# A change to a kernel

A Trainium2 kernel in raw Bass. Each change is traced through the code before it is run; then its result is given, and at the end why.

## The inputs

From the reference program:

~~~python
kernel_name = 'mk_vit_tower_d1_tok_img1024_r4_37e685'
~~~

The reference program's inputs, by name, type and shape:

~~~text
x: float32 [64, 3, 96, 96]
L0_tok_W: float32 [256, 768]
L0_tok_b: float32 [256]
L0_tok_cls_token: float32 [1, 1, 256]
L0_tok_pos_enc: float32 [1, 37, 256]
L0_attn_time_mix_k: float32 [256]
L0_attn_time_mix_v: float32 [256]
L0_attn_time_mix_r: float32 [256]
L0_attn_time_decay: float32 [256]
L0_attn_time_first: float32 [256]
L0_attn_Wk: float32 [256, 256]
L0_attn_Wv: float32 [256, 256]
L0_attn_Wr: float32 [256, 256]
L0_attn_Wo: float32 [256, 256]
L0_attn_ln_w: float32 [256]
L0_attn_ln_b: float32 [256]
L0_ffn_w_gate: float32 [704, 256]
L0_ffn_w_up: float32 [704, 256]
L0_ffn_w_down: float32 [256, 704]
~~~

## The kernel

This version passes the check below. Parts that the changes do not touch are left out, as marked.

~~~python
from contextlib import ExitStack
import concourse.bass as bass
from concourse import mybir
F32 = mybir.dt.float32
I32 = mybir.dt.int32
BF16 = mybir.dt.bfloat16
ALU = mybir.AluOpType
ACT = mybir.ActivationFunctionType
AX = mybir.AxisListType
P = 128
IMAGES, CH, SIDE, PATCH = 64, 3, 96, 16
NP = SIDE // PATCH
T = NP * NP + 1
C = 256
KC = C // P
FEAT = CH * PATCH * PATCH
FC = FEAT // P
INNER = 704
IC = -(-INNER // P)
IL = INNER - (IC - 1) * P
BLK = 16
XB, HB = C // BLK, INNER // BLK
GI = 17
GROUPS = -(-IMAGES // GI)
LAST = GROUPS - 1
GI_LAST = IMAGES - LAST * GI
GT = GI * T
GT_LAST = GI_LAST * T
HALF = -(-GI // 2) * T
TILES = -(-GT // P)
PIECES = [(0, 256), (256, 256), (512, 192)]
NPC = len(PIECES)
EPS = 1e-5
BELOW_ONE = 1.0 - 2.0 ** -22
MAGIC = float(2 ** 22)
B_BANKS, A_BANKS = 5, 3
GU_JOBS = 2 * KC * 2
DN_JOBS = 4
B_PRE = GU_JOBS + DN_JOBS
QUADS = [(0, 0), (1, 0), (0, 1), (1, 1)]
def is_first(grp):
    return isinstance(grp, int) and grp == 0
def is_last(grp):
    return isinstance(grp, int) and grp == LAST
def tokens(grp):
    return GT_LAST if is_last(grp) else GT
def tiles(grp):
    return -(-tokens(grp) // P)
def tile(grp, j):
    return min(P, tokens(grp) - P * j)
def halves(grp):
    images = tokens(grp) // T
    cut = -(-images // 2) * T
    return (0, cut), (cut, tokens(grp))
def a_order(n):
    order = [("em", i) for i in range(4)] + [("zt", i) for i in range(3)]
    order += ([("em", 4)] if n > 4 else []) + [("zt", i) for i in range(3, n)]
    order += [(kind, q) for q in range(3) for kind in "rkv"] + [("wo", 0), ("wo", 1)]
    return order + [(kind, 3) for kind in "rkv"] + [("wo", i) for i in range(2, n)]
def b_order(n):
    order = [("xt", 0)]
    for j in range(n + 1):
        order += [("gu", j, p) for p in range(NPC)] if j < n else []
        order += [("ht", j - 1, 0), ("ht", j - 1, 1), ("dn", j - 1)] if j >= 1 else []
        order += [("xt", j + 1)] if j + 1 < n else []
    return order
A_JOBS, B_JOBS = len(a_order(TILES)), len(b_order(TILES))
assert A_JOBS % A_BANKS == 0 and B_JOBS % B_BANKS == 0
def build(nc, patches, patches_last, w_embed, vectors, w_mix, b, cls_token, pos_enc, w_gate, w_up, w_down, out):
    out_v = out.rearrange("i t c -> (i t) c")
    ctx = ExitStack()
    with ctx:
        def sb(name, shape, dt=F32):
            return ctx.enter_context(nc.sbuf_tensor(name, shape, dt))
        def sem(name):
            return ctx.enter_context(nc.semaphore(name))
# ... lines 77 to 109 left out
        rkv = sb("rkv", [P, KC, GT])
        h2 = sb("h2", [P, TILES, C])
# ... lines 112 to 132 left out
        banks = [ctx.enter_context(nc.psum_tensor(f"bank{i}", [P, 512], F32)) for i in range(8)]
        full = [sem(f"bank_full{i}") for i in range(8)]
        free = [sem(f"bank_free{i}") for i in range(8)]
# ... lines 136 to 162 left out
        s_xq = sem("x_quant_step")
        s_xdq = sem("x_dequantised")
        s_xdqt = sem("x_on_channels")
        s_silu = sem("silu_ready")
        s_hq = sem("h_quant_step")
        s_hdq = sem("h_dequantised")
        s_hdqt = sem("h_on_channels")
        s_out = sem("result_stored")
        def a_bank(grp, kind, i):
            n = a_order(tiles(grp)).index((kind, i))
            return B_BANKS + n % A_BANKS, grp * (A_JOBS // A_BANKS) + n // A_BANKS
        def b_bank(grp, *job):
            n = B_PRE + b_order(tiles(grp)).index(job)
            return n % B_BANKS, grp * (B_JOBS // B_BANKS) + n // B_BANKS
        def b_pre(n):
            return n % B_BANKS, n // B_BANKS
        CREDIT = TILES
        WQ_STEPS = 9
        XQ_STEPS = 8
        PAIRS = -(-TILES // 2)
        HQ_STEPS = 8
        KV_STEPS = 2
# ... lines 185 to 188 left out
        def _(sp):
            def load_patches(grp):
                src = patches_last if is_last(grp) else patches[bass.ds(grp, 1), :, :, :].rearrange("o p c n -> p (o c) n")
                sp.dma_start(patch_t[:, :, 0:tokens(grp)], src).then_inc(s_x, 16)
            def store(grp, *js):
                for j in js:
                    bank, used = b_bank(grp, "dn", j)
                    sp.wait_ge(free[bank], used + 1)
                    sp.dma_start(out_v[bass.ds(grp * GT + j * P, tile(grp, j)), :],
                                 res[0:tile(grp, j), j, :]).then_inc(s_out, 16)
# ... lines 199 to 208 left out
            load_ffn(1, w_up)
            sp.dma_start(att_t[:, :, :, :], w_mix).then_inc(s_att, 16)
            sp.dma_start(dn_nat[:, :, :], w_down.rearrange("(d p) n -> p d n", p=P)).then_inc(s_dn, 16)
            def next_patches(grp, done):
                bank, used = a_bank(done, "em", tiles(done) - 1)
                sp.wait_ge(full[bank], used + 1)
                load_patches(grp)
            next_patches(1, 0)
            with sp.Fori(0, LAST - 2) as g:
                store(g, 0, 1)
                next_patches(g + 2, g + 1)
                store(g, *range(2, TILES))
            store(LAST - 2, 0, 1)
            next_patches(LAST, LAST - 1)
            store(LAST - 2, *range(2, TILES))
            store(LAST - 1, *range(TILES))
            store(LAST, *range(tiles(LAST)))
            sp.wait_ge(s_out, 16 * (CREDIT + TILES * LAST + tiles(LAST)))
        @block.gpsimd
        def _(pool):
            nc.gpsimd.memset(ident[:, :], 0.0).then_inc(s_const, 1)
            nc.gpsimd.memset(onehot[:, :], 0.0).then_inc(s_const, 1)
            pool.wait_ge(s_const, 2)
            nc.gpsimd.affine_select(out=ident[:, :], in_=ident[:, :], compare_op=ALU.not_equal, fill=1.0,
# ... lines 233 to 241 left out
            def small(out, in0, in1, op, step):
                nc.gpsimd.tensor_tensor(out, in0, in1, op).then_inc(step, 1)
            def ln1_small(grp, j):
                n = tile(grp, j)
                base = (grp * TILES + j) * LN1_STEPS
                neg, one = cst[0:n, 2:3], cst[0:n, 3:4]
                pool.wait_ge(s_bn1, 3 * (grp * TILES + j) + 3)
                small(ln1[0:n, j, 0:2], var1[0:n, j, :], cst[0:n, 0:2], ALU.pow, s_ln1)
                small(ln1[0:n, j, 2:3], mv1[0:n, j, 0:1], neg, ALU.mult, s_ln1)
                pool.wait_ge(s_ln1, base + 2)
                small(ln1[0:n, j, 3:5], ln1[0:n, j, 0:2], ln1[0:n, j, 2:3].broadcast_to([n, 2]), ALU.mult, s_ln1)
                small(ln1[0:n, j, 5:6], ln1[0:n, j, 0:1], one, ALU.add, s_ln1)
            def ln3_small(grp, j):
                n = tile(grp, j)
                pool.wait_ge(s_bn3, 3 * (grp * TILES + j) + 3)
                base = (grp * TILES + j) * LN3_STEPS
                small(ln3[0:n, j, 1:2], ln3[0:n, j, 0:1], cst[0:n, 0:1], ALU.pow, s_ln3)
                small(ln3[0:n, j, 2:3], mv3[0:n, j, 0:1], cst[0:n, 2:3], ALU.mult, s_ln3)
                pool.wait_ge(s_ln3, base + 2)
                small(ln3[0:n, j, 3:4], ln3[0:n, j, 1:2], ln3[0:n, j, 2:3], ALU.mult, s_ln3)
            def blocks(ap):
                return ap.rearrange("p (k e) -> p k e", e=BLK)
            def x_dequant(grp, j):
                n = tile(grp, j)
                pool.wait_ge(s_xq, (grp * PAIRS + j // 2 + 1) * XQ_STEPS)
                nc.gpsimd.tensor_tensor(blocks(x_dq[0:n, j, :]), blocks(x_q[0:n, j, :]),
                                        x_sc[0:n, j, :].unsqueeze(2).broadcast_to([n, XB, BLK]),
                                        ALU.mult).then_inc(s_xdq, 1)
            def h_dequant(grp, j):
                n = tile(grp, j)
                pool.wait_ge(s_hq, (grp * TILES + j + 1) * HQ_STEPS)
                nc.gpsimd.tensor_tensor(blocks(h_dq[0:n, j % 2, :]), blocks(h_q[0:n, j % 2, :]),
                                        h_sc[0:n, j, :].unsqueeze(2).broadcast_to([n, HB, BLK]),
                                        ALU.mult).then_inc(s_hdq, 1)
            def phase(a, b):
                for j in range(-1, TILES):
                    if b is not None and 0 <= j < tiles(b):
                        h_dequant(b, j)
                    if a is not None:
                        for i in {-1: (0,), 0: (1, 2), 1: (3,), 2: (4,)}.get(j, ()):
                            if i < tiles(a):
                                ln1_small(a, i)
                    if b is not None and j in (0, 2):
                        for i in range(j + 2, min(j + 4, tiles(b))):
                            x_dequant(b, i)
                if a is not None:
                    ln3_small(a, 0)
                    ln3_small(a, 1)
                    x_dequant(a, 0)
                    x_dequant(a, 1)
                    for j in range(2, tiles(a)):
                        ln3_small(a, j)
            phase(0, None)
            with pool.Fori(0, LAST - 1) as g:
                phase(g + 1, g)
            phase(LAST, LAST - 1)
            phase(None, LAST)
        @block.scalar
        def _(act):
            act.dma_start(vec[:, :, :], vectors).then_inc(s_vec, 16)
            act.dma_start(pos[:, :], pos_enc[0, :, :]).then_inc(s_par, 16)
# ... lines 303 to 305 left out
            for part in range(3):
                act.dma_start(pos_rows[part * T:(part + 1) * T, :], pos_part[:, part, :]).then_inc(s_pos3, 16)
            def norm(grp, j):
                n = tile(grp, j)
                bank, used = a_bank(grp, "em", j)
                act.wait_ge(s_ln1, (grp * TILES + j + 1) * LN1_STEPS)
                nc.scalar.activation(z[0:n, j, :], banks[bank][0:n, 0:C], ACT.Identity,
                                     scale=ln1[0:n, j, 1:2], bias=ln1[0:n, j, 4:5]).then_inc(s_z, 1)
                nc.scalar.activation(hu[0:n, j, :], banks[bank][0:n, 0:C], ACT.Identity,
                                     scale=ln1[0:n, j, 5:6], bias=ln1[0:n, j, 3:4]).then_inc(free[bank], 1)
            def affine(grp, j):
                n = tile(grp, j)
                bank, used = a_bank(grp, "zt", j)
                act.wait_ge(full[bank], used + 1)
                nc.scalar.activation(xt[:, 0, j * P:j * P + n], banks[bank][:, 0:n], ACT.Identity,
                                     scale=vec[:, 3, 0:1], bias=vec[:, 4, 0:1]).then_inc(s_xt, 1)
                nc.scalar.activation(xt[:, 1, j * P:j * P + n], banks[bank][:, P:P + n], ACT.Identity,
                                     scale=vec[:, 3, 1:2], bias=vec[:, 4, 1:2]).then_inc(free[bank], 1)
            def own_parts(grp, hf):
                lo, hi = halves(grp)[hf]
                bank, used = a_bank(grp, "zt", min(-(-hi // P), tiles(grp)) - 1)
                act.wait_ge(free[bank], used + 1)
                for m in (2, 0, 1):
                    for k in range(KC):
                        nc.scalar.activation(mixed[:, m, k, lo:hi], xt[:, k, lo:hi], ACT.Copy,
                                             scale=vec[:, m, k:k + 1]).then_inc(s_mix, 1)
            def receptance(grp, i):
                d, hf = QUADS[i]
                lo, hi = halves(grp)[hf]
                bank, used = a_bank(grp, "r", i)
                act.wait_ge(full[bank], used + 1)
                nc.scalar.activation(r_sb[:, d, lo:hi], banks[bank][:, 0:hi - lo], ACT.Tanh,
                                     scale=0.5).then_inc(free[bank], 1)
            def x_norm(grp, j):
                n = tile(grp, j)
                act.wait_ge(s_ln3, (grp * TILES + j + 1) * LN3_STEPS)
                nc.scalar.activation(u2[0:n, j, :], h2[0:n, j, :], ACT.Identity,
                                     scale=ln3[0:n, j, 1:2], bias=ln3[0:n, j, 3:4]).then_inc(s_u2, 1)
            def x_out(grp, j):
                n = tile(grp, j)
                bank, used = b_bank(grp, "xt", j)
                act.wait_ge(full[bank], used + 1)
                nc.scalar.activation(x_dqt[:, j, :, 0:n],
                                     banks[bank][:, 0:KC * P].rearrange("p (k n) -> p k n", k=KC)[:, :, 0:n],
                                     ACT.Copy).then_inc(free[bank], 1)
            def silus(grp, j):
                n = tile(grp, j)
                if not (isinstance(grp, int) and grp == 0 and j == 0):
                    before = (grp, j - 1) if j else (grp - 1, tiles(grp - 1) - 1)
                    bank, used = b_bank(before[0], "gu", before[1], NPC - 1)
                    act.wait_ge(free[bank], used + 1)
                for p, (c0, cn) in enumerate(PIECES):
                    bank, used = b_bank(grp, "gu", j, p)
                    act.wait_ge(full[bank], used + 1)
                    nc.scalar.activation(silu[0:n, c0:c0 + cn], banks[bank][0:n, 0:cn], ACT.Silu).then_inc(s_silu, 1)
            def h_out(grp, j):
                n = tile(grp, j)
                for half in range(2):
# ... lines 364 to 366 left out
                    if half == 0:
                        nc.scalar.activation(h_dqt[:, j % 2, 0:3, 0:n], src[:, :, 0:n], ACT.Copy).then_inc(free[bank], 1)
                    else:
                        nc.scalar.activation(h_dqt[:, j % 2, 3:5, 0:n], src[:, 0:2, 0:n], ACT.Copy).then_inc(s_hdqt, 1)
                        nc.scalar.activation(h_dqt[0:IL, j % 2, 5, 0:n], src[0:IL, 2, 0:n], ACT.Copy).then_inc(free[bank], 1)
            def ffn_weights():
                n = 0
                for m in range(2):
                    for k in range(KC):
                        for lo, hi in ((0, 384), (384, INNER)):
                            bank, used = b_pre(n)
                            act.wait_ge(full[bank], used + 1)
                            parts = []
                            for c0, cn in PIECES:
                                s, e = max(lo, c0), min(hi, c0 + cn)
                                if s < e:
                                    parts.append((2 * c0 + m * cn + s - c0, s - lo, e - s))
                            for i, (d0, s0, w) in enumerate(parts):
                                ins = nc.scalar.activation(gu_t[:, k, d0:d0 + w], banks[bank][:, s0:s0 + w], ACT.Copy)
                                ins.then_inc(free[bank] if i == len(parts) - 1 else s_wt, 1)
                            n += 1
                for c0, c1 in ((0, 2), (2, 4), (4, 5), (5, 6)):
                    bank, used = b_pre(n)
                    act.wait_ge(full[bank], used + 1)
                    rows = IL if c1 == IC else P
                    nc.scalar.activation(dn_t[0:rows, c0:c1, :].rearrange("p c n -> p (c n)"),
                                         banks[bank][0:rows, 0:(c1 - c0) * C], ACT.Copy).then_inc(free[bank], 1)
                    n += 1
            def phase(a, b):
                if b is not None:
                    x_out(b, 0)
                if a is not None:
                    norm(a, 0)
                for j in range(TILES + 1):
                    if b is not None and j < tiles(b):
                        silus(b, j)
                    if a is not None:
                        if j == 3:
                            if tiles(a) > 4:
                                affine(a, 4)
                            receptance(a, 0)
                        if j == 4:
                            receptance(a, 2)
                    if b is not None:
                        if 1 <= j <= tiles(b):
                            h_out(b, j - 1)
                        if j + 1 < tiles(b):
                            x_out(b, j + 1)
                    if a is not None:
                        if j == 0:
                            norm(a, 1)
                            norm(a, 2)
                        if j == 1:
                            norm(a, 3)
                            affine(a, 0)
                            affine(a, 1)
                            affine(a, 2)
                            own_parts(a, 0)
                        if j == 2:
                            if tiles(a) > 4:
                                norm(a, 4)
                            affine(a, 3)
                        if j == 3:
                            own_parts(a, 1)
                            receptance(a, 1)
                        if j == 4:
                            x_norm(a, 0)
                            x_norm(a, 1)
                            receptance(a, 3)
                if a is not None:
                    for j in range(2, tiles(a)):
                        x_norm(a, j)
                if b is None:
                    ffn_weights()
            act.wait_ge(s_vec, 16)
            nc.scalar.activation(decay_sg[:, :], vec[:, 5, :], ACT.Sigmoid).then_inc(s_act, 1)
            nc.scalar.activation(first_e[:, :], vec[:, 6, :], ACT.Exp).then_inc(s_act, 1)
            phase(0, None)
            with act.Fori(0, LAST - 1) as g:
                phase(g + 1, g)
            phase(LAST, LAST - 1)
            phase(None, LAST)
        @block.vector
        def _(dve):
            dve.wait_ge(s_par, 48)
            nc.vector.tensor_tensor(pos[:, :], pos[:, :], pos_add[:, :], ALU.add).then_inc(s_pos, 1)
            left = pos[:, :]
# ... lines 454 to 471 left out
            def blocks(ap):
                return ap.rearrange("p (k e) -> p k e", e=BLK)
# ... lines 474 to 497 left out
            def weight_quant(i):
                m, u = divmod(i, 4)
                if m < 2:
                    dve.wait_ge(s_gu[m], 32)
                    i0, i1 = ((0, 2), (2, 4), (4, 5), (5, 6))[u]
                    n, nb = (IL if u == 3 else P), (i1 - i0) * XB
                    src = gu_nat[0:n, m, i0:i1, :].rearrange("p i c -> p (i c)")
                else:
                    dve.wait_ge(s_dn, 16)
                    n, nb = P, HB
                    src = dn_nat[:, u, :]
                w = nb * BLK
                base = i * WQ_STEPS
                if i:
                    dve.wait_ge(s_wq, base)
                grid(src, n, nb, w_sc[0:n, 0:nb], s_wq, base)
                grid_end(n, nb, w_q[0:n, 0:w], s_wq, base)
                dve.wait_ge(s_wq, base + 8)
                nc.vector.tensor_tensor(blocks(src), blocks(w_q[0:n, 0:w]),
                                        w_sc[0:n, 0:nb].unsqueeze(2).broadcast_to([n, nb, BLK]),
                                        ALU.mult).then_inc(s_wq, 1)
            def stats1_(grp, j):
                n = tile(grp, j)
                bank, used = a_bank(grp, "em", j)
                dve.wait_ge(full[bank], used + 1)
                nc.vector.bn_stats(stats1[0:n, j, :], banks[bank][0:n, 0:C]).then_inc(s_bn1, 1)
                base = 3 * (grp * TILES + j)
                dve.wait_ge(s_bn1, base + 1)
                nc.vector.memset(mark[:, :], 0.0)
                nc.vector.bn_aggr(mv1[0:n, j, :], stats1[0:n, j, :]).then_inc(s_bn1, 1)
                dve.wait_ge(s_bn1, base + 2)
                nc.vector.scalar_tensor_tensor(var1[0:n, j, :], cst[0:n, 4:6], mv1[0:n, j, 1:2], cst[0:n, 6:8],
                                               ALU.mult, ALU.add).then_inc(s_bn1, 1)
            def mix(grp, hf):
                lo, hi = halves(grp)[hf]
                for i, m in enumerate((2, 0, 1)):
                    for k in range(KC):
                        dve.wait_ge(s_mix, grp * 12 + hf * 6 + i * KC + k + 1)
                        own = mixed[:, m, k, lo:hi].rearrange("p (i t) -> p i t", t=T)[:, :, 1:T]
                        prev = xt[:, k, lo:hi].rearrange("p (i t) -> p i t", t=T)[:, :, 0:T - 1]
                        nc.vector.scalar_tensor_tensor(own, prev, one_minus[:, m, k:k + 1], own,
                                                       ALU.mult, ALU.add).then_inc(s_mixed, 1)
            def kv(grp, i):
                d, hf = QUADS[i]
                lo, hi = halves(grp)[hf]
                kb, ku = a_bank(grp, "k", i)
                vb, vu = a_bank(grp, "v", i)
                rb, ru = a_bank(grp, "r", i)
                base = (grp * 4 + i) * KV_STEPS
                w = hi - lo
                K, V = banks[kb][:, 0:w], banks[vb][:, 0:w]
                dve.wait_ge(full[kb], ku + 1)
                nc.vector.tensor_tensor_scan(s_sb[:, 0:w], decay_t[:, d, 0:w], K, 0.0,
                                             ALU.mult, ALU.add).then_inc(s_kv, 1)
                dve.wait_ge(s_kv, base + 1)
                nc.vector.scalar_tensor_tensor(sk_sb[:, 0:w], s_sb[:, 0:w], first_e[:, d:d + 1], K,
                                               ALU.mult, ALU.add).then_inc(free[kb], 1)
                dve.wait_ge(free[kb], ku + 1)
                dve.wait_ge(full[vb], vu + 1)
                nc.vector.scalar_tensor_tensor(skv_sb[:, 0:w], sk_sb[:, 0:w], 0.5, V,
                                               ALU.mult, ALU.mult).then_inc(free[vb], 1)
                dve.wait_ge(free[vb], vu + 1)
                dve.wait_ge(free[rb], ru + 1)
                nc.vector.scalar_tensor_tensor(rkv[:, d, lo:hi], r_sb[:, d, lo:hi], 1.0, skv_sb[:, 0:w],
                                               ALU.add, ALU.mult).then_inc(s_kv, 1)
            def add_mixing(grp, j):
                n = tile(grp, j)
                bank, used = a_bank(grp, "wo", j)
                base = 3 * (grp * TILES + j)
                hb, hu_ = a_bank(grp, "em", j)
                dve.wait_ge(free[hb], hu_ + 1)
                dve.wait_ge(full[bank], used + 1)
                nc.vector.tensor_tensor(h2[0:n, j, :], banks[bank][0:n, 0:C], hu[0:n, j, :], ALU.add).then_inc(free[bank], 1)
                dve.wait_ge(free[bank], used + 1)
                nc.vector.bn_stats(stats3[0:n, j, :], h2[0:n, j, :]).then_inc(s_bn3, 1)
                dve.wait_ge(s_bn3, base + 1)
                nc.vector.memset(mark[:, :], 0.0)
                nc.vector.bn_aggr(mv3[0:n, j, :], stats3[0:n, j, :]).then_inc(s_bn3, 1)
                dve.wait_ge(s_bn3, base + 2)
                nc.vector.tensor_scalar(ln3[0:n, j, 0:1], mv3[0:n, j, 1:2], EPS, None, ALU.add).then_inc(s_bn3, 1)
            def x_quant(grp, pair):
                j0 = 2 * pair
                k = min(2, tiles(grp) - j0)
                n = P if k == 2 else tile(grp, j0)
                base = (grp * PAIRS + pair) * XQ_STEPS
                dve.wait_ge(s_u2, grp * TILES + j0 + k)
                grid(u2[0:n, j0:j0 + k, :].rearrange("p j c -> p (j c)"), n, k * XB,
                     x_sc[0:n, j0:j0 + k, :].rearrange("p j b -> p (j b)"), s_xq, base)
                grid_end(n, k * XB, x_q[0:n, j0:j0 + k, :].rearrange("p j c -> p (j c)"), s_xq, base)
                dve.wait_ge(s_xq, base + 8)
            def hidden(grp, j):
                n = tile(grp, j)
                for p, (c0, cn) in enumerate(PIECES):
                    bank, used = b_bank(grp, "gu", j, p)
                    dve.wait_ge(s_silu, NPC * (grp * TILES + j) + p + 1)
                    nc.vector.tensor_tensor(hid[0:n, c0:c0 + cn], banks[bank][0:n, cn:2 * cn],
                                            silu[0:n, c0:c0 + cn], ALU.mult).then_inc(free[bank], 1)
                dve.wait_ge(free[bank], used + 1)
            def h_quant(grp, j):
                n = tile(grp, j)
                base = (grp * TILES + j) * HQ_STEPS
                grid(hid[0:n, :], n, HB, h_sc[0:n, j, :], s_hq, base)
                grid_end(n, HB, h_q[0:n, j % 2, :], s_hq, base)
                dve.wait_ge(s_hq, base + 8)
            def result(grp, j):
                n = tile(grp, j)
                bank, used = b_bank(grp, "dn", j)
                if j == 0:
                    dve.wait_ge(s_out, (grp + 1) * (16 * TILES))
                dve.wait_ge(full[bank], used + 1)
                nc.vector.tensor_tensor(res[0:n, j, :], banks[bank][0:n, 0:C], h2[0:n, j, :], ALU.add).then_inc(free[bank], 1)
            WEIGHT_PARTS = (1, 3, 4, 6, 8, 10, 10)
            def phase(a, b):
                if a is not None:
                    stats1_(a, 0)
                for j in range(TILES + 1):
                    if a is not None:
                        if j == 2:
                            mix(a, 0)
                        if j == 4:
                            kv(a, 1)
                    if b is not None and j < tiles(b):
                        hidden(b, j)
                        h_quant(b, j)
                    if a is not None:
                        for i in {0: (1, 2), 1: (3,), 2: (4,)}.get(j, ()):
                            if i < tiles(a):
                                stats1_(a, i)
                        if j == 3:
                            kv(a, 0)
                        if j == 4:
                            kv(a, 2)
                    if b is not None:
                        if j in (0, 2) and j + 2 < tiles(b):
                            x_quant(b, j // 2 + 1)
                        if 1 <= j <= tiles(b) and j < TILES:
                            result(b, j - 1)
                    if a is not None:
                        if j == 3:
                            mix(a, 1)
                        if j == 4:
                            add_mixing(a, 0)
                            add_mixing(a, 1)
                            kv(a, 3)
                            x_quant(a, 0)
                    if b is None:
                        for i in range(WEIGHT_PARTS[j], WEIGHT_PARTS[j + 1]):
                            weight_quant(i)
                if b is not None and tiles(b) == TILES:
                    result(b, TILES - 1)
                if a is not None:
                    for j in range(2, tiles(a)):
                        add_mixing(a, j)
            weight_quant(0)
            phase(0, None)
            with dve.Fori(0, LAST - 1) as g:
                phase(g + 1, g)
            phase(LAST, LAST - 1)
            phase(None, LAST)
        @block.tensor
        def _(pe):
            def take(job):
                bank, used = job
                if not (isinstance(used, int) and used == 0):
                    pe.wait_ge(free[bank], used)
                return banks[bank], full[bank]
            def embed(grp, j):
                n = tile(grp, j)
                if j == 0:
                    if is_first(grp):
                        pe.wait_ge(s_const, 14)
                        pe.wait_ge(s_pos3, 48)
                        pe.wait_ge(s_w, 16)
                    else:
                        pe.wait_ge(s_x, grp * 16)
                if is_first(grp):
                    pe.wait_ge(s_x0[j], 16)
                ps, done = take(a_bank(grp, "em", j))
                nc.tensor.matmul(ps[0:n, 0:C], onehot[:, j * P:j * P + n], pos_rows[:, :], start=True, stop=False)
                for c in range(FC):
                    last = nc.tensor.matmul(ps[0:n, 0:C], patch_t[:, c, j * P:j * P + n], w_t[:, c, :],
                                            start=False, stop=(c == FC - 1))
                last.then_inc(done, 1)
            def z_turn(grp, j):
                n = tile(grp, j)
                pe.wait_ge(s_z, grp * TILES + j + 1)
                ps, done = take(a_bank(grp, "zt", j))
                for k in range(KC):
                    last = nc.tensor.transpose(ps[:, k * P:k * P + n], z[0:n, j, k * P:(k + 1) * P], ident[0:n, 0:n])
                last.then_inc(done, 1)
            def project(grp, i):
                d, hf = QUADS[i]
                lo, hi = halves(grp)[hf]
                for n, (kind, m) in enumerate((("r", 2), ("k", 0), ("v", 1))):
                    pe.wait_ge(s_mixed, grp * 12 + hf * 6 + KC * (n + 1))
                    ps, done = take(a_bank(grp, kind, i))
                    for k in range(KC):
                        last = nc.tensor.matmul(ps[:, 0:hi - lo], att_t[:, m, k, d * P:(d + 1) * P],
                                                mixed[:, m, k, lo:hi], start=(k == 0), stop=(k == KC - 1))
                    last.then_inc(done, 1)
            def mix_out(grp, j):
                n = tile(grp, j)
                need = 2 if j * P + n <= halves(grp)[0][1] else 4
                pe.wait_ge(s_kv, (grp * 4 + need) * KV_STEPS)
                ps, done = take(a_bank(grp, "wo", j))
                for k in range(KC):
                    last = nc.tensor.matmul(ps[0:n, 0:C], rkv[:, k, j * P:j * P + n], att_t[:, 3, k, :],
                                            start=(k == 0), stop=(k == KC - 1))
                last.then_inc(done, 1)
            def x_turn(grp, j):
                n = tile(grp, j)
                pe.wait_ge(s_xdq, grp * TILES + j + 1)
                ps, done = take(b_bank(grp, "xt", j))
                for k in range(KC):
                    last = nc.tensor.transpose(ps[:, k * P:k * P + n], x_dq[0:n, j, k * P:(k + 1) * P], ident[0:n, 0:n])
                last.then_inc(done, 1)
            def gate_up(grp, j):
                n = tile(grp, j)
                bank, used = b_bank(grp, "xt", j)
                pe.wait_ge(free[bank], used + 1)
                for p, (c0, cn) in enumerate(PIECES):
                    ps, done = take(b_bank(grp, "gu", j, p))
                    for k in range(KC):
                        last = nc.tensor.matmul(ps[0:n, 0:2 * cn], x_dqt[:, j, k, 0:n], gu_t[:, k, 2 * c0:2 * (c0 + cn)],
                                                start=(k == 0), stop=(k == KC - 1))
                    last.then_inc(done, 1)
            def h_turn(grp, j):
                n = tile(grp, j)
                pe.wait_ge(s_hdq, grp * TILES + j + 1)
                for half in range(2):
                    ps, done = take(b_bank(grp, "ht", j, half))
                    for k in range(3):
                        c = 3 * half + k
                        rows = IL if c == IC - 1 else P
                        last = nc.tensor.transpose(ps[0:rows, k * P:k * P + n], h_dq[0:n, j % 2, c * P:c * P + rows],
                                                   ident[0:n, 0:n])
                    last.then_inc(done, 1)
            def down(grp, j):
                n = tile(grp, j)
                for half in range(2):
                    bank, used = b_bank(grp, "ht", j, half)
                    pe.wait_ge(free[bank], used + 1)
                ps, done = take(b_bank(grp, "dn", j))
                for c in range(IC):
                    rows = IL if c == IC - 1 else P
                    last = nc.tensor.matmul(ps[0:n, 0:C], h_dqt[0:rows, j % 2, c, 0:n], dn_t[0:rows, c, :],
                                            start=(c == 0), stop=(c == IC - 1))
                last.then_inc(done, 1)
            def ffn_weights():
                n = 0
                for m in range(2):
                    pe.wait_ge(s_wq, (4 * m + 4) * WQ_STEPS)
                    for k in range(KC):
                        for i0, i1 in ((0, 3), (3, IC)):
                            ps, done = take(b_pre(n))
                            for i in range(i0, i1):
                                rows = IL if i == IC - 1 else P
                                last = nc.tensor.transpose(ps[:, (i - i0) * P:(i - i0) * P + rows],
                                                           gu_nat[0:rows, m, i, k * P:(k + 1) * P],
                                                           ident[0:rows, 0:rows])
                            last.then_inc(done, 1)
                            n += 1
                pe.wait_ge(s_wq, 10 * WQ_STEPS)
                for c0, c1 in ((0, 2), (2, 4), (4, 5), (5, 6)):
                    ps, done = take(b_pre(n))
                    for c in range(c0, c1):
                        rows = IL if c == IC - 1 else P
                        for d in range(KC):
                            last = nc.tensor.transpose(ps[0:rows, (c - c0) * C + d * P:(c - c0) * C + (d + 1) * P],
                                                       dn_nat[:, d, c * P:c * P + rows], ident[:, :])
                    last.then_inc(done, 1)
                    n += 1
            def phase(a, b):
                if b is not None:
                    x_turn(b, 0)
                if a is not None:
                    embed(a, 0)
                for j in range(TILES + 1):
                    if b is not None and j < tiles(b):
                        gate_up(b, j)
                    if a is not None:
                        if j == 1:
                            embed(a, 3)
                        if j == 2 and tiles(a) > 4:
                            embed(a, 4)
                        if j == 3:
                            if tiles(a) > 4:
                                z_turn(a, 4)
                            if b is None:
                                pe.wait_ge(s_att, 16)
                            project(a, 0)
                        if j == 4:
                            project(a, 2)
                    if b is not None:
                        if 1 <= j <= tiles(b):
                            h_turn(b, j - 1)
                            down(b, j - 1)
                        if j + 1 < tiles(b):
                            x_turn(b, j + 1)
                    if a is not None:
                        if j == 0:
                            embed(a, 1)
                            embed(a, 2)
                        if j == 1:
                            for i in range(3):
                                z_turn(a, i)
                        if j == 2:
                            z_turn(a, 3)
                        if j == 3:
                            project(a, 1)
                        if j == 4:
                            mix_out(a, 0)
                            mix_out(a, 1)
                            project(a, 3)
                if a is not None:
                    for j in range(2, tiles(a)):
                        mix_out(a, j)
                    if b is None:
                        ffn_weights()
            phase(0, None)
            with pe.Fori(0, LAST - 1) as g:
                phase(g + 1, g)
            phase(LAST, LAST - 1)
            phase(None, LAST)
def _layout(inputs):
    import numpy as np
    def on_contraction(w):
        return w.T.reshape(-1, P, w.shape[0]).transpose(1, 0, 2)
# ... lines 826 to 841 left out
def kernel(**inputs):
# ... lines 843 to 848 left out
    for name, a in _layout({k: _np.asarray(v) for k, v in inputs.items()}).items():
        a = _np.ascontiguousarray(a)
        arrays[f"in_{name}"] = a
        args.append(nc.dram_tensor(f"in_{name}", a.shape, _mybir.dt.from_np(a.dtype), kind="ExternalInput").ap())
    out = nc.dram_tensor("out", (64, 37, 256), _mybir.dt.float32, kind="ExternalOutput").ap()
# ... lines 854 to 857 left out
~~~

## The check

Each version is built for the chip and then run in the instruction-level simulator with its race detector on. The run must end, and the outputs must be finite and agree with the reference within bounds. A version can fail by a data race, a semaphore race, a deadlock, NaN or inf, wrong values, a read of memory that it has not written, or a refusal by the build. The simulator fills memory that was never written with NaN and refuses most reads of bytes that still belong to an earlier tile.

## Change 1, to the kernel above

~~~diff
--- before.py
+++ after.py
@@ -52,11 +52,12 @@
     images = tokens(grp) // T
     cut = -(-images // 2) * T
     return (0, cut), (cut, tokens(grp))
-def a_order(n):
-    order = [("em", i) for i in range(4)] + [("zt", i) for i in range(3)]
-    order += ([("em", 4)] if n > 4 else []) + [("zt", i) for i in range(3, n)]
+def a_order(last=False):
+    order = [("em", 2), ("em", 3)] + [("zt", i) for i in range(3)]
+    order += ([] if last else [("em", 4)]) + [("zt", 3)] + ([] if last else [("zt", 4)])
     order += [(kind, q) for q in range(3) for kind in "rkv"] + [("wo", 0), ("wo", 1)]
-    return order + [(kind, 3) for kind in "rkv"] + [("wo", i) for i in range(2, n)]
+    order += [(kind, 3) for kind in "rkv"] + ([] if last else [("em", 0)]) + [("wo", 2), ("wo", 3)]
+    return order + ([] if last else [("wo", 4), ("em", 1)])
 def b_order(n):
     order = [("xt", 0)]
     for j in range(n + 1):
@@ -64,7 +65,7 @@
         order += [("ht", j - 1, 0), ("ht", j - 1, 1), ("dn", j - 1)] if j >= 1 else []
         order += [("xt", j + 1)] if j + 1 < n else []
     return order
-A_JOBS, B_JOBS = len(a_order(TILES)), len(b_order(TILES))
+A_JOBS, B_JOBS = len(a_order()), len(b_order(TILES))
 assert A_JOBS % A_BANKS == 0 and B_JOBS % B_BANKS == 0
 def build(nc, patches, patches_last, w_embed, vectors, w_mix, b, cls_token, pos_enc, w_gate, w_up, w_down, out):
     out_v = out.rearrange("i t c -> (i t) c")
@@ -169,7 +170,12 @@
         s_hdqt = sem("h_on_channels")
         s_out = sem("result_stored")
         def a_bank(grp, kind, i):
-            n = a_order(tiles(grp)).index((kind, i))
+            if kind == "em" and i < 2:
+                if is_first(grp):
+                    return B_BANKS + i, 0
+                grp, n = grp - 1, a_order().index((kind, i)) + 2
+            else:
+                n = a_order(is_last(grp)).index((kind, i)) + 2
             return B_BANKS + n % A_BANKS, grp * (A_JOBS // A_BANKS) + n // A_BANKS
         def b_bank(grp, *job):
             n = B_PRE + b_order(tiles(grp)).index(job)
@@ -215,12 +221,12 @@
                 load_patches(grp)
             next_patches(1, 0)
             with sp.Fori(0, LAST - 2) as g:
-                store(g, 0, 1)
+                store(g, 0)
                 next_patches(g + 2, g + 1)
-                store(g, *range(2, TILES))
-            store(LAST - 2, 0, 1)
+                store(g, *range(1, TILES))
+            store(LAST - 2, 0)
             next_patches(LAST, LAST - 1)
-            store(LAST - 2, *range(2, TILES))
+            store(LAST - 2, *range(1, TILES))
             store(LAST - 1, *range(TILES))
             store(LAST, *range(tiles(LAST)))
             sp.wait_ge(s_out, 16 * (CREDIT + TILES * LAST + tiles(LAST)))
@@ -274,23 +280,31 @@
                                         h_sc[0:n, j, :].unsqueeze(2).broadcast_to([n, HB, BLK]),
                                         ALU.mult).then_inc(s_hdq, 1)
             def phase(a, b):
-                for j in range(-1, TILES):
-                    if b is not None and 0 <= j < tiles(b):
+                after = None if a is None or is_last(a) else a + 1
+                for j in range(TILES + 1):
+                    if b is not None and j < tiles(b):
                         h_dequant(b, j)
                     if a is not None:
-                        for i in {-1: (0,), 0: (1, 2), 1: (3,), 2: (4,)}.get(j, ()):
+                        for i in {0: (2, 3), 1: (4,)}.get(j, ()):
                             if i < tiles(a):
                                 ln1_small(a, i)
-                    if b is not None and j in (0, 2):
-                        for i in range(j + 2, min(j + 4, tiles(b))):
+                        if j == 4:
+                            ln3_small(a, 0)
+                            ln3_small(a, 1)
+                            x_dequant(a, 0)
+                            x_dequant(a, 1)
+                            if after is not None:
+                                ln1_small(after, 0)
+                        if j == 5:
+                            for i in range(2, tiles(a)):
+                                ln3_small(a, i)
+                            if after is not None:
+                                ln1_small(after, 1)
+                    if b is not None and j < 2:
+                        for i in range(2 * j + 2, min(2 * j + 4, tiles(b))):
                             x_dequant(b, i)
-                if a is not None:
-                    ln3_small(a, 0)
-                    ln3_small(a, 1)
-                    x_dequant(a, 0)
-                    x_dequant(a, 1)
-                    for j in range(2, tiles(a)):
-                        ln3_small(a, j)
+            ln1_small(0, 0)
+            ln1_small(0, 1)
             phase(0, None)
             with pool.Fori(0, LAST - 1) as g:
                 phase(g + 1, g)
@@ -393,20 +407,23 @@
                                          banks[bank][0:rows, 0:(c1 - c0) * C], ACT.Copy).then_inc(free[bank], 1)
                     n += 1
             def phase(a, b):
-                if b is not None:
-                    x_out(b, 0)
-                if a is not None:
-                    norm(a, 0)
+                after = None if a is None or is_last(a) else a + 1
                 for j in range(TILES + 1):
                     if b is not None and j < tiles(b):
                         silus(b, j)
                     if a is not None:
-                        if j == 3:
+                        if j == 1:
+                            affine(a, 0)
+                            affine(a, 1)
+                            affine(a, 2)
+                        if j == 2:
+                            affine(a, 3)
                             if tiles(a) > 4:
                                 affine(a, 4)
-                            receptance(a, 0)
-                        if j == 4:
-                            receptance(a, 2)
+                        if j in (3, 4):
+                            receptance(a, 1 if j == 3 else 3)
+                        if j == 5:
+                            x_norm(a, 2)
                     if b is not None:
                         if 1 <= j <= tiles(b):
                             h_out(b, j - 1)
@@ -414,33 +431,37 @@
                             x_out(b, j + 1)
                     if a is not None:
                         if j == 0:
-                            norm(a, 1)
                             norm(a, 2)
+                            norm(a, 3)
                         if j == 1:
-                            norm(a, 3)
-                            affine(a, 0)
-                            affine(a, 1)
-                            affine(a, 2)
                             own_parts(a, 0)
-                        if j == 2:
                             if tiles(a) > 4:
                                 norm(a, 4)
-                            affine(a, 3)
+                        if j == 2:
+                            receptance(a, 0)
+                            own_parts(a, 1)
                         if j == 3:
-                            own_parts(a, 1)
-                            receptance(a, 1)
+                            receptance(a, 2)
                         if j == 4:
                             x_norm(a, 0)
                             x_norm(a, 1)
-                            receptance(a, 3)
-                if a is not None:
-                    for j in range(2, tiles(a)):
-                        x_norm(a, j)
-                if b is None:
-                    ffn_weights()
+                            if after is not None:
+                                norm(after, 0)
+                        if j == 5:
+                            if b is not None:
+                                x_out(a, 0)
+                            for i in range(3, tiles(a)):
+                                x_norm(a, i)
+                            if after is not None:
+                                norm(after, 1)
+                            if b is None:
+                                ffn_weights()
+                                x_out(a, 0)
             act.wait_ge(s_vec, 16)
             nc.scalar.activation(decay_sg[:, :], vec[:, 5, :], ACT.Sigmoid).then_inc(s_act, 1)
             nc.scalar.activation(first_e[:, :], vec[:, 6, :], ACT.Exp).then_inc(s_act, 1)
+            norm(0, 0)
+            norm(0, 1)
             phase(0, None)
             with act.Fori(0, LAST - 1) as g:
                 phase(g + 1, g)
@@ -566,6 +587,9 @@
                 base = 3 * (grp * TILES + j)
                 hb, hu_ = a_bank(grp, "em", j)
                 dve.wait_ge(free[hb], hu_ + 1)
+                if j == TILES - 1 and not is_first(grp):
+                    rb, ru = b_bank(grp - 1, "dn", j)
+                    dve.wait_ge(free[rb], ru + 1)
                 dve.wait_ge(full[bank], used + 1)
                 nc.vector.tensor_tensor(h2[0:n, j, :], banks[bank][0:n, 0:C], hu[0:n, j, :], ALU.add).then_inc(free[bank], 1)
                 dve.wait_ge(free[bank], used + 1)
@@ -606,49 +630,58 @@
                     dve.wait_ge(s_out, (grp + 1) * (16 * TILES))
                 dve.wait_ge(full[bank], used + 1)
                 nc.vector.tensor_tensor(res[0:n, j, :], banks[bank][0:n, 0:C], h2[0:n, j, :], ALU.add).then_inc(free[bank], 1)
-            WEIGHT_PARTS = (1, 3, 4, 6, 8, 10, 10)
+            WEIGHT_PARTS = (3, 4, 5, 6, 8, 9, 10)
             def phase(a, b):
-                if a is not None:
-                    stats1_(a, 0)
+                after = None if a is None or is_last(a) else a + 1
                 for j in range(TILES + 1):
-                    if a is not None:
-                        if j == 2:
-                            mix(a, 0)
-                        if j == 4:
-                            kv(a, 1)
                     if b is not None and j < tiles(b):
                         hidden(b, j)
                         h_quant(b, j)
                     if a is not None:
-                        for i in {0: (1, 2), 1: (3,), 2: (4,)}.get(j, ()):
-                            if i < tiles(a):
-                                stats1_(a, i)
+                        if j == 0:
+                            stats1_(a, 2)
+                            stats1_(a, 3)
+                        if j == 1 and tiles(a) > 4:
+                            stats1_(a, 4)
+                        if j == 2:
+                            kv(a, 0)
                         if j == 3:
-                            kv(a, 0)
+                            kv(a, 1)
                         if j == 4:
-                            kv(a, 2)
+                            kv(a, 3)
+                        if j == 5:
+                            add_mixing(a, 2)
+                            add_mixing(a, 3)
+                            if after is not None:
+                                stats1_(after, 1)
                     if b is not None:
-                        if j in (0, 2) and j + 2 < tiles(b):
-                            x_quant(b, j // 2 + 1)
-                        if 1 <= j <= tiles(b) and j < TILES:
+                        if j < 2 and 2 * j + 2 < tiles(b):
+                            x_quant(b, j + 1)
+                        if 1 <= j <= tiles(b):
                             result(b, j - 1)
                     if a is not None:
+                        if j == 1:
+                            mix(a, 0)
+                        if j == 2:
+                            mix(a, 1)
                         if j == 3:
-                            mix(a, 1)
-                        if j == 4:
+                            kv(a, 2)
                             add_mixing(a, 0)
                             add_mixing(a, 1)
-                            kv(a, 3)
+                        if j == 4:
                             x_quant(a, 0)
+                        if j == 4 and after is not None:
+                            stats1_(after, 0)
+                        if j == 5 and tiles(a) > 4:
+                            add_mixing(a, 4)
                     if b is None:
                         for i in range(WEIGHT_PARTS[j], WEIGHT_PARTS[j + 1]):
                             weight_quant(i)
-                if b is not None and tiles(b) == TILES:
-                    result(b, TILES - 1)
-                if a is not None:
-                    for j in range(2, tiles(a)):
-                        add_mixing(a, j)
             weight_quant(0)
+            stats1_(0, 0)
+            stats1_(0, 1)
+            for i in range(1, WEIGHT_PARTS[0]):
+                weight_quant(i)
             phase(0, None)
             with dve.Fori(0, LAST - 1) as g:
                 phase(g + 1, g)
@@ -768,52 +801,62 @@
                     last.then_inc(done, 1)
                     n += 1
             def phase(a, b):
-                if b is not None:
-                    x_turn(b, 0)
-                if a is not None:
-                    embed(a, 0)
+                after = None if a is None or is_last(a) else a + 1
                 for j in range(TILES + 1):
                     if b is not None and j < tiles(b):
                         gate_up(b, j)
                     if a is not None:
                         if j == 1:
-                            embed(a, 3)
-                        if j == 2 and tiles(a) > 4:
+                            z_turn(a, 0)
+                            z_turn(a, 1)
+                            z_turn(a, 2)
+                        if j == 2 and tiles(a) > 4 and b is None:
+                            pass
+                        if j == 3:
+                            project(a, 1)
+                        if j == 4:
+                            project(a, 3)
+                        if j == 5:
+                            mix_out(a, 2)
+                            mix_out(a, 3)
+                    if b is not None and 1 <= j <= tiles(b):
+                        h_turn(b, j - 1)
+                    if a is not None:
+                        if j == 1 and tiles(a) > 4:
                             embed(a, 4)
-                        if j == 3:
+                        if j == 2:
+                            z_turn(a, 3)
                             if tiles(a) > 4:
                                 z_turn(a, 4)
                             if b is None:
                                 pe.wait_ge(s_att, 16)
                             project(a, 0)
-                        if j == 4:
-                            project(a, 2)
+                        if j == 5:
+                            if tiles(a) > 4:
+                                mix_out(a, 4)
+                            if after is not None:
+                                embed(after, 1)
                     if b is not None:
                         if 1 <= j <= tiles(b):
-                            h_turn(b, j - 1)
                             down(b, j - 1)
                         if j + 1 < tiles(b):
                             x_turn(b, j + 1)
                     if a is not None:
                         if j == 0:
-                            embed(a, 1)
                             embed(a, 2)
-                        if j == 1:
-                            for i in range(3):
-                                z_turn(a, i)
-                        if j == 2:
-                            z_turn(a, 3)
+                            embed(a, 3)
                         if j == 3:
-                            project(a, 1)
-                        if j == 4:
+                            project(a, 2)
                             mix_out(a, 0)
                             mix_out(a, 1)
-                            project(a, 3)
-                if a is not None:
-                    for j in range(2, tiles(a)):
-                        mix_out(a, j)
-                    if b is None:
-                        ffn_weights()
+                        if j == 4 and after is not None:
+                            embed(after, 0)
+                        if j == 5:
+                            if b is None:
+                                ffn_weights()
+                            x_turn(a, 0)
+            embed(0, 0)
+            embed(0, 1)
             phase(0, None)
             with pe.Fori(0, LAST - 1) as g:
                 phase(g + 1, g)
~~~

### Trace

1. The diff, in order.
- `a_order` is re-ordered: em0 and em1 of the next group now sit inside the current group's list. It touches PSUM banks 5 to 7.
- `a_bank` adds an offset of 2 and maps em0/em1 to `grp - 1`.
- SP: only tile 0 is stored before `next_patches`.
- Pool, ACT, DVE and PE phases are re-ordered with `after = a + 1`. They touch ln1, z, hu, xt, mixed, rkv, h2 and x_dqt.
- `add_mixing` gains a wait for j = 4.
- `WEIGHT_PARTS` changes, and prologues are added on four engines.

2. Bank arithmetic. TILES = 5, LAST = 3, and the last group has 4 tiles. The full list has 2+3+1+2+9+2+3+1+2+2 = 27 jobs, and 27 % 3 = 0. Group 0: em0 is (5,0), em1 is (6,0), em2 has n=2 and is (7,0), em3 has n=3 and is (5,1). In-list em0 has index 22, n=24, bank 5, use 8. wo2, wo3, wo4 have n=25, 26, 27, and em1 has n=28, bank 6, use 9. Group 1's em2 is 27+2=29, bank 7, use 9. The numbering is continuous with no gap.

3. Does PE issue in that order? j0: embed 2, 3. j1: z_turn 0-2, embed 4. j2: z_turn 3, 4, project 0. j3: project 1, project 2, mix_out 0, 1. j4: project 3, embed(after,0). j5: mix_out 2, 3, 4, embed(after,1). This equals the list. The last group omits em4, zt4, wo4 and the next em0/em1 in both places. The b jobs keep their order; xt0 of group a follows dn4 of group b, and in group 0 it follows the 12 pre jobs (n=12, bank 2, use 2).

4. Do `embed(after, ·)` calls have their patches? embed(g,0) waits `s_x >= grp*16`. `next_patches(1,0)` waits full[6] >= 3: em1, zt0, em4, so the patch reads of group 0 are over. For group 2, SP needs store(0,0), freed by result(0,0) at j1 of phase(1,0), then em4 of group 1 at j1. The load is ready before embed(2,0) at j4. For group 3, `s_x` reaches 48 the same way. A symbolic `after` equal to 3 embeds only tiles 0 and 1, which are full (481 tokens).

5. Could the stages deadlock, j0 to j2? em3 needs norm(a,0) and zt0 needs norm(a,1), both from the previous phase or prologue. zt1 and zt2 need norm 2 and 3 at ACT j0. ACT j1 `affine(a,0..2)` waits on z_turn before h_turn on PE; gate_up(1) before it needs only earlier frees. em4 needs affine 0. At j2 ACT waits on zt3, which follows h_turn(b,1); its banks come from dn0 (result(b,0), DVE j1) and xt2 (x_out, ACT j1). DVE j2 `kv(a,0)` waits for receptance 0, which follows x_out(b,3) on ACT; that needs down(b,1) and x_turn(b,3) after project 0. Their banks come from gu2_0 and gu2_1, freed by hidden(b,2) ahead of kv 0. r0, k0, v0 need norm 4, affine 3 and affine 4, all earlier. No cycle.

6. j3 to j5. r1 needs receptance 0; k1 and v1 need kv 0. r2 needs receptance 1 (early at j3); k2 and v2 need kv 1. wo0 needs receptance 2; wo1 needs kv 2. Tiles 0 and 1 end at 128 and 256, at most 333 (259 in the last group), so they need two kv rounds only. k3 and v3 need add_mixing 0 and 1, done at DVE j3. em0' needs receptance 3. wo4 needs norm(after,0) at ACT j4, which needs pool's ln1(after,0), itself after x_dequant(a,0/1), fed by DVE x_quant(a,0) and then stats1(after,0). em1' needs add_mixing 2, issued before stats1(after,1). result(b,4) needs h_out(b,4), which waits on ACT only for x_norm(a,2) first; that needs add_mixing 2 and ln3 2. ACT's later x_norm 4 needs add_mixing 4, after result 4. x_out(a,0) follows h_out(b,4), and x_turn(a,0) has x_dq from pool j4. Acyclic.

7. First trip, b None. ACT does norm(after,1), `ffn_weights()`, then x_out(a,0); PE does embed(after,1), ffn, x_turn(a,0). Weight parts: 0, then 1 and 2, then 3, 4, 5, 6-7, 8, 9: all ten, and `WEIGHT_PARTS[j+1]` stays within index 6. `s_att` is waited before project 0.

8. Counting semaphores. s_bn1, s_ln1 and s_z advance as 0,1,2,3,4 per group, since each phase does 2,3,4 and then the next group's 0,1. s_kv runs quads 0,1,2,3. s_u2, s_bn3 and s_ln3 run 0 to 4. s_xq runs pair 0 at j4, then pairs 1 and 2 at j0 and j1; u2 tiles 2 to 4 were written at j5 before. These bases match.

9. Is h2 overwritten before `result` reads it? result(b,0) is at j1 and result(b,1) at j2, before add_mixing 0, 1 at j3. result 2 and 3 come at j3 and j4, before add_mixing 2, 3 at j5. add_mixing 4 follows result(b,4) and waits on `free[rb]`; the tile skipped by the last group needs none. Result order is on one engine's strict FIFO, with further semaphore waits between.

10. Early norms: norm(after,0) writes hu and z tile 0. add_mixing(a,0) read hu at DVE j3, before stats1(after,0), which norm waits on through s_bn1 and s_ln1. z_turn(a,0) precedes embed(after,0) on PE. Tile 1 has the same chain. ln1 tile 0 for `after` is written behind the em0' embed, which needed receptance 3, later on ACT than norm(a,0). Safe.

11. Other reuse. kv(a,0) writes rkv after full k0, which PE reaches after the previous mix_out 4. kv 2 writes columns from 333 (259 last) while mix_out 0, 1 read 0:256. own_parts writes mixed behind zt, later on PE than the old projects. x_out(a,0) writes x_dqt tile 0 after gate_up(b,0). own_parts(0) covers tiles 0-2 (zt2), and own_parts(1) waits zt4, or zt3 in the last group.

12. SP and s_out: result(b,0) needs (b+1)*80, credit plus all earlier stores; those are issued before that SP point without needing it. silus(b,0) at g=0 waits free[0] >= 2, met by pre jobs 0 and 5.

13. `grid`, `grid_end`, `load_ffn`, `h_out` are partly hidden; their callers keep the closing waits, such as `dve.wait_ge(s_xq, base + 8)`. The last tail drops only `j < TILES`, which now lets result(b,4) run at j5.

14. No fault was found. The riskiest access is norm(after,0) writing hu[0] and em0' reusing bank 5; the s_ln1 wait and `take` on receptance 3 close it. The forecast is a pass.

Verdict before the run: it passes the check (chance of passing: 84 in 100).

### Result

The version passed the check.

## Why change 1 passed

A near version failed with a data race:

~~~text
RaceCondition: Single-core race (core 0)
WRITE(h2) without proper synchronization with prior op READ(h2) which is DVE instruction #341, but this WRITE is only synchronized with DVE instructions through #339.
Prior Instruction I-2060 : DVE TensorTensor wait:S[bank_full1]>=R[DVE_tmp_2057] out=[dt.float32@res_set+1024:[[1280, 117], [1, 256]]] in=[dt.float32@bank1_set:[[512, 117], [1, 256]], dt.float32@h2_set+1024:[[1280, 117], [1, 256]]] op=AluOpType.add  update:S[bank_free1]++1
[cut]
~~~

From that version to this one:

~~~diff
--- before.py
+++ after.py
@@ -588,4 +588,7 @@
                 hb, hu_ = a_bank(grp, "em", j)
                 dve.wait_ge(free[hb], hu_ + 1)
+                if j == TILES - 1 and not is_first(grp):
+                    rb, ru = b_bank(grp - 1, "dn", j)
+                    dve.wait_ge(free[rb], ru + 1)
                 dve.wait_ge(full[bank], used + 1)
                 nc.vector.tensor_tensor(h2[0:n, j, :], banks[bank][0:n, 0:C], hu[0:n, j, :], ALU.add).then_inc(free[bank], 1)
~~~

The easiest place to break is DVE j5. There `result(b, j - 1)` reads `h2[0:n, 4, :]` and the next DVE work is `add_mixing(a, 4)`, which overwrites it. The other waits in `add_mixing` before the write are on ACT (`free[hb]`, from `norm`) and PE (`full[bank]`, from `mix_out`), and both of those come before `down(b,4)`, which `result` waits for, so neither shows that `result` has finished. The added lines `rb, ru = b_bank(grp - 1, "dn", j)` and `dve.wait_ge(free[rb], ru + 1)` wait on the increment that `result` itself makes.

The near version lacks just those lines. Its message names this read: `res_set+1024` and `h2_set+1024` are tile 4 (4 × 256), 117 partitions are 629 − 512, and `bank1` is dn4 (12 + 34 = 46, 46 % 5 = 1). The WRITE is likely the `tensor_tensor` of `add_mixing`, "only synchronized with DVE instructions through #339", while the read is #341.

The rule is the message's: order on the DVE queue does not count as synchronisation. In the kernel before the change, `add_mixing` of tiles 2 and 3 stood between the two, and their waits on later DVE increments covered the read. Tiles 0 to 3 still have such waits between. `is_first` is exempt because no earlier result exists, and the last group has no tile 4. A chip run: not run.

The trace in hindsight. The forecast was right. Step 9 decided it: it names the read of h2 by `result` before its overwrite and closes tile 4 with `free[rb]`. Its FIFO remark alone would not suffice, as the near version shows; the wait does.

Step 13 is false: "drops only `j < TILES`". The diff also removes the trailing `result(b, TILES - 1)` block and the `add_mixing` loop after it, whose tiles 2 and 3 used to separate that read from the write of tile 4.

Step 5 is false after group 0 where it says em3 needs norm(a,0): in a later group em3 is job 3 of its group, and the job before it on bank 5 is wo4 of the group before (n=27), so `take` waits there for `add_mixing` of tile 4. That comes from the previous phase, so no cycle follows. The other recounted banks, uses and thresholds of steps 2 to 8 and 10 to 12 hold, what step 5 says of r0, k0 and v0 only in the groups of five tiles: in the last group they need affine 1, 2 and 3. Step 14 ranks other accesses as riskiest, ahead of the one the near version broke. The pass settles, for the simulator, the doubt of step 13 about the hidden helpers.

To carry over. When a re-ordering puts a DVE write right behind a DVE read of the same tile, look for a wait on that read's own increment, or on a later DVE increment, before the write; list the waits that the removed calls between them supplied.
